# Two graph layers over sorted edges: attention, aggregation, row normalisation

A Trainium2 kernel in raw Bass, and a series of changes to it. Each change is traced through the code, then its result is given.

The kernel sorts the edges by destination and then by source, using one-hot counting on the tensor and vector engines and indirect DMA scatters from the pool queue into `order_dram`. The scalar engine loads the ordered rows back with `load_order` and writes the sorted keys to `sorted_dram` with `store_sorted`. A dense loop over `G` groups of node rows normalises `x` into `x1`, multiplies by `W1` and stores both results, and the loops `by_dst` and `by_src` then gather, aggregate and scatter the rows that have edges. Each engine runs its own instruction stream; `steps` peels the first and last trips and loops over the rest, with buffers such as `xin`, `yout`, `pays` and `idxs` chosen by the step's position. Semaphore counts alone order the engines and the DMAs.

## The inputs

The reference program's inputs, by name, type and shape:

~~~text
x: float32 [50000, 256]
src: int32 [12500]
dst: int32 [12500]
edge_attr_128: float32 [12500, 128]
L0_gnn_Wn: float32 [256, 256]
L0_gnn_bn: float32 [256]
L0_gnn_We: float32 [256, 128]
L0_gnn_be: float32 [256]
L0_gnn_attn: float32 [1, 1, 256]
L1_gnn_W1: float32 [256, 256]
L1_gnn_b1: float32 [256]
L1_gnn_W2: float32 [256, 256]
L1_gnn_b2: float32 [256]
~~~

## The kernel

This version passes the check below. Parts that the changes do not touch are left out, as marked.

~~~python
from contextlib import ExitStack
import concourse.bass as bass
from concourse import mybir
P = 128
D = 256
DE = 128
GT = 4
LO = 256
XW = D + 1
BIG = 1.0e38
SKIP = 100000.0
EPS = 1e-5
SLOPE = 0.01
TINY = 1e-16
ALU = mybir.AluOpType
ACT = mybir.ActivationFunctionType
F32 = mybir.dt.float32
BF16 = mybir.dt.bfloat16
I32 = mybir.dt.int32
DST, SRC = 0, 1
def wait(eng, sem, value):
    if isinstance(value, int) and value <= 0:
        return
    eng.wait_ge(sem, value)
def steps(eng, n, unroll, head, tail, body):
    lo = -(-head // unroll)
    hi = (n - tail) // unroll
    for q in range(lo * unroll):
        body(q, q // unroll, q % unroll)
    with eng.Fori(lo, hi) as m:
        for u in range(unroll):
            body(m * unroll + u, m, u)
    for q in range(hi * unroll, n):
        body(q, q // unroll, q % unroll)
def build(nc, x, src, dst, edge_attr, Wn, bn, We, be, attn, W1, b1, W2, b2, out):
    N = x.shape[0]
    E = src.shape[0]
    T = -(-E // P)
    T = -(-T // GT) * GT
    Q = T // GT
    FT, LT = E // P, E % P
    GN = P * GT
    G = -(-N // GN)
    LP = (N - (G - 1) * GN) // GT
    assert (G - 1) * GN + LP * GT == N and N < 256 * 256 - 1
    PADKEY = float(N)
    HB = -(-(N // LO + 1) // 2)
    assert HB <= P
    EC = 2 * GT
    NEC = FT // EC
    x1_dram = nc.dram_tensor("x1_scratch", [N, D], F32).ap()
    keyrow_dram = [nc.dram_tensor(f"keys_scratch{k}", [T, P], F32).ap() for k in (DST, SRC)]
    order_dram = [nc.dram_tensor(f"order_scratch{k}", [T * P, 3], F32).ap() for k in (DST, SRC)]
    sorted_dram = [nc.dram_tensor(f"sorted_scratch{k}", [T, P], F32).ap() for k in (DST, SRC)]
    with ExitStack() as ctx:
        def sb(name, shape, dt=F32):
            return ctx.enter_context(nc.sbuf_tensor(name, shape, dt))
        def sem(name):
            return ctx.enter_context(nc.semaphore(name))
        def sems(name, n):
            return [sem(f"{name}{i}") for i in range(n)]
        bank = [ctx.enter_context(nc.psum_tensor(f"bank{i}", [P, 512], F32)) for i in range(8)]
        X = sb("X", [P, T, XW])
# ... lines 64 to 156 left out
        s_keyd = sem("key_rows_in_dram")
        s_ea = sems("edge_features_loaded", 4)
        s_eau = sem("edge_features_used")
        s_onehot = sems("onehots", 2)
        s_hist = sem("histogram")
# ... lines 162 to 165 left out
        s_kb = [sems(f"key_spread{k}_", 2) for k in (DST, SRC)]
        s_kbu = sems("key_spread_used", 2)
        s_hT = sems("onehot_turned", 2)
        s_hTc = sems("onehot_turned_copied", 2)
# ... lines 170 to 173 left out
        s_rank = sem("ranks")
        s_scat = [sems(f"order_scattered{k}_", 2) for k in (DST, SRC)]
        s_ord = sem("order_loaded")
        s_ordf = sem("order_rows_ready")
# ... lines 178 to 180 left out
        s_idx = sem("indices_ready")
        s_sortd = sem("sorted_keys_in_dram")
        s_xones = sem("ones_columns")
        s_xg = sem("src_rows_gathered")
        s_idxs = sems("index_columns_staged", 3)
        s_xin = sems("x_loaded", 4)
        s_st1 = sem("x_stats")
        s_sq1 = sem("x_std")
        s_x1 = sem("x1_ready")
        s_x1st = sems("x1_stored", 4)
        s_tp = sem("x1_turned")
        s_tpc = sem("x1_turned_copied")
        s_r = sem("r_ready")
        s_st2 = sem("r_stats")
        s_sq2 = sem("r_std")
        s_nm2 = sem("r_scales")
        s_y = sem("y_ready")
        s_yst = sems("y_stored", 4)
        s_xdot = sem("x_dots")
        s_xdotT = sem("x_dots_turned")
        s_ends = sem("row_ends")
        s_endsT = sem("row_ends_turned")
        s_cs = sem("carries")
        s_csT = sem("carries_turned")
        s_expin = sem("exp_input")
        s_exp = sem("exp_done")
        s_wT = sem("weights_turned")
        s_wc = sem("edge_weights_ready")
        s_kb3 = [sems(f"sorted_spread{k}_", 2) for k in (DST, SRC)]
        s_sel = sems("select_ready", 2)
        s_agg = sems("aggregated", 2)
# ... lines 212 to 227 left out
        s_xd = sems("dst_x_rows_gathered", 2)
        s_xs = sems("src_x1_rows_gathered", 4)
        s_z = sems("neighbour_x1_rows_gathered", 4)
        s_x1sc = sems("x1_scattered", 2)
        s_ysc = [sems(f"y_scattered{k}_", 4) for k in (DST, SRC)]
        s_m = sems("moments", 4)
        s_rc = sems("reciprocals", 4)
        s_den = sems("denominators", 2)
        def wait_apart(eng, sem, value):
            if not isinstance(value, int):
                value = eng.snap(value)
                eng.wait_ge(s_const, 3)
                eng.wait_ge(s_const, 2)
            wait(eng, sem, value)
        def grp(dram, g, parts=P):
            if isinstance(g, int):
                return dram[g * GN:g * GN + parts * GT].rearrange("(p j) d -> p (j d)", j=GT)
            return dram[0:(G - 1) * GN].rearrange("(g p j) d -> p g (j d)", p=P, j=GT)[:, bass.ds(g, 1), :] \
                .rearrange("p a f -> p (a f)")
        def spread(dram, q):
            v = dram.rearrange("(q j) c -> q (j c)", j=GT)
            return v[bass.ds(q, 1), :].rearrange("a f -> (a f)").partition_broadcast(P)
        def counted(m, u, off, n):
            return m * (4 // n) + (u + off) // n
        def in_range(q, lo, hi):
            return not isinstance(q, int) or lo <= q < hi
        def parts(g):
            return LP if isinstance(g, int) and g == G - 1 else P
        def rbank(h_par, p):
            return bank[4 + 2 * h_par + p]
        def full(ap):
            return ap[:].rearrange("p j d -> p (j d)")
        block = ctx.enter_context(nc.Block())
        @block.sync
        def _(sp):
            for w, t in ((Wn, 0), (W1, 1), (W2, 2)):
                sp.dma_start(xin[t][:, 0:2, :], w.rearrange("(b p) k -> p b k", b=2)).then_inc(s_w, 16)
            sp.dma_start(yout[0][:, 0, :].rearrange("p (b k) -> p b k", b=2),
                         We.rearrange("(b p) k -> p b k", b=2)).then_inc(s_w, 16)
            sp.wait_ge(s_const, 1)
            for k, key in ((DST, dst), (SRC, src)):
                sp.dma_start(keyrow_i[k][0:FT, :], key[0:FT * P].rearrange("(t p) -> t p", p=P)).then_inc(s_krow, 16)
                sp.dma_start(keyrow_i[k][FT:FT + 1, 0:LT],
                             key[FT * P:E].rearrange("(a p) -> a p", a=1)).then_inc(s_krow, 16)
            with nc.allow_non_contiguous_dma(reason="256 weights of the attention vector and biases as columns"):
                sp.dma_start(attn_c[:], attn.rearrange("a h (b p) -> p (a h b)", b=2)).then_inc(s_small, 16)
                sp.dma_start(bsum_c[:, 0, :], bn.rearrange("(b p) -> p b", b=2)).then_inc(s_small, 16)
                sp.dma_start(bsum_c[:, 1, :], be.rearrange("(b p) -> p b", b=2)).then_inc(s_small, 16)
            for i, b in enumerate((bn, b1, b2)):
                sp.dma_start(bias32[:, i, :], b.partition_broadcast(3)).then_inc(s_small, 16)
            sp.wait_ge(s_wt, 3)
            sp.wait_ge(s_vu, 1)
            def features(c, m, u):
                wait_apart(sp, s_eau, EC * (c - 3))
                v = edge_attr[0:NEC * EC * P].rearrange("(c t p) d -> p c t d", p=P, t=EC)
                sp.dma_start(full(xin[u]).rearrange("p (t d) -> p t d", d=DE),
                             v[:, bass.ds(c, 1)].rearrange("p a t d -> p (a t) d")).then_inc(s_ea[u], 16)
            steps(sp, NEC, 4, 4, 0, features)
            c = NEC
            for t in range(NEC * EC, FT + 1):
                rows = P if t < FT else LT
                sp.wait_ge(s_eau, EC * (c - 3))
                sp.dma_start(xin[c % 4][0:rows, 0, 0:DE], edge_attr[t * P:t * P + rows]).then_inc(s_ea[c % 4], 16)
                c += 1
            for k in (DST, SRC):
                sp.wait_ge(s_keyd, 32)
                def load(q, m, u):
                    wait_apart(sp, s_kbu[k], q - 1)
                    if k == SRC and isinstance(q, int) and q < 2:
                        sp.wait_ge(s_kbu[DST], Q)
                    sp.dma_start(full(kB[u]), spread(keyrow_dram[k], q)).then_inc(s_kb[k][u], 16)
                steps(sp, Q, 2, 2, 0, load)
            sp.wait_ge(s_eau, FT + 1)
            def dense(g, m, u):
                last = isinstance(g, int) and g == G - 1
                if not isinstance(g, int) or g < G:
                    n = LP if last else P
                    wait_apart(sp, s_tp, 2 * (g - 4) + 2)
                    wait_apart(sp, s_x1st[u], 16 * m)
                    sp.dma_start(full(xin[u])[0:n], grp(x, g, n)).then_inc(s_xin[u], 16)
                if not isinstance(g, int) or 2 <= g < G + 2:
                    h, hu = g - 2, (u - 2) % 4
                    n = LP if isinstance(h, int) and h == G - 1 else P
                    wait_apart(sp, s_x1, GT * h + GT)
                    sp.dma_start(grp(x1_dram, h, n), full(xin[hu])[0:n]).then_inc(s_x1st[hu], 16)
                if not isinstance(g, int) or g >= 4:
                    h, hu = g - 4, u
                    n = LP if isinstance(h, int) and h == G - 1 else P
                    wait_apart(sp, s_y, GT * h + GT)
                    sp.dma_start(grp(out, h, n), full(yout[hu])[0:n]).then_inc(s_yst[hu], 16)
            steps(sp, G + 4, 4, 4, 6, dense)
            sp.wait_ge(s_sortd, 32)
            for k in (DST, SRC):
                def load3(q, m, u):
                    if k == SRC and isinstance(q, int) and q < 2:
                        sp.wait_ge(s_sel[DST], Q)
                    if k == DST and isinstance(q, int) and q < 2:
                        sp.wait_ge(s_kbu[SRC], Q)
                    wait_apart(sp, s_sel[k], q - 1)
                    sp.dma_start(full(kB[u]), spread(sorted_dram[k], q)).then_inc(s_kb3[k][u], 16)
                steps(sp, Q, 2, 2, 0, load3)
        @block.gpsimd
        def _(pool):
            g = nc.gpsimd
            for k in (DST, SRC):
                last = g.memset(keyrow_i[k][:], N)
# ... lines 334 to 342 left out
            last.then_inc(s_const, 1)
            pool.wait_ge(s_const, 2)
            g.affine_select(out=ident[:], in_=ident[:], compare_op=ALU.not_equal, fill=1.0, base=0,
                            pattern=[[-1, P]], channel_multiplier=1)
# ... lines 347 to 356 left out
            staged = [0, 0, 0]
            def stage(role, idx, h, slot):
                g.tensor_copy(idxs[:, role, slot, :], idx[:, bass.ds(GT * h, GT)]).then_inc(s_idxs[role], 1)
                wait_apart(pool, s_idxs[role], staged[role] + h + 1)
            def at(role, slot, j):
                return bass.IndirectOffsetOnAxis(ap=idxs[:, role, slot, j:j + 1], axis=0)
            def gather(dst_ap, table, where, s):
                g.indirect_dma_start(out=dst_ap, out_offset=None, in_=table, in_offset=where).then_inc(s, 16)
            def scatter(table, src_ap, where, s):
                g.indirect_dma_start(out=table, out_offset=where, in_=src_ap, in_offset=None,
                                     bounds_check=N - 1, oob_is_err=False).then_inc(s, 16)
            def scatter_order(k):
                pool.wait_ge(s_rank, k + 1)
                for u in range(2 * k):
                    pool.wait_ge(s_scat[DST][u], 16 * GT * len(range(u, Q, 2)))
                def group(q, m, u):
                    wait_apart(pool, s_scat[k][u], 16 * GT * m)
                    g.tensor_copy(pays[:, u], pay[:, bass.ds(q * GT, GT), :])
                    stage(0, rank_i[k], q, u)
                    for j in range(GT):
                        g.indirect_dma_start(out=order_dram[k], out_offset=at(0, u, j), in_=pays[:, u, j, :],
                                             in_offset=None).then_inc(s_scat[k][u], 16)
                steps(pool, Q, 2, 2, 0, group)
                staged[0] += Q
            scatter_order(DST)
            pool.wait_ge(s_idx, 1)
            pool.wait_ge(s_xones, 1)
            for t in range(T):
                gather(X[:, t, 0:D], x, bass.IndirectOffsetOnAxis(ap=idx_src[DST][:, t:t + 1], axis=0), s_xg)
            scatter_order(SRC)
            for u in range(2):
                pool.wait_ge(s_scat[SRC][u], 16 * GT * len(range(u, Q, 2)))
            for u in range(4):
                pool.wait_ge(s_x1st[u], 16 * len(range(u, G, 4)))
                pool.wait_ge(s_yst[u], 16 * len(range(u, G, 4)))
            def by_dst(q, m, u):
                known = isinstance(q, int)
                if not known or q < Q:
                    wait_apart(pool, s_hst, GT * (q - 1))
                    stage(0, idx_dst[DST], q, u % 2)
                    for j in range(GT):
                        gather(xin[u % 2][:, j, :], x, at(0, u % 2, j), s_xd[u % 2])
                if not known or 3 <= q < Q + 3:
                    h, hu = q - 3, (u - 3) % 4
                    wait_apart(pool, s_ey[DST], GT * h + GT)
                    stage(1, idx_out[DST], h, hu)
                    for j in range(GT):
                        scatter(out, yout[hu][:, j, :], at(1, hu, j), s_ysc[DST][hu])
                if not known or 2 <= q < Q + 2:
                    h, hu = q - 2, u % 2
                    wait_apart(pool, s_ex1, GT * h + GT)
                    stage(2, idx_out[DST], h, hu)
                    for j in range(GT):
                        scatter(x1_dram, xin[2 + hu][:, j, :], at(2, hu, j), s_x1sc[hu])
            steps(pool, Q + 3, 4, 4, 4, by_dst)
            staged = [n + Q for n in staged]
            for u in range(2):
                pool.wait_ge(s_x1sc[u], 16 * GT * len(range(u, Q, 2)))
            for u in range(4):
                pool.wait_ge(s_ysc[DST][u], 16 * GT * len(range(u, Q, 4)))
            def by_src(q, m, u):
                known = isinstance(q, int)
                if not known or q < Q:
                    wait_apart(pool, s_tc[SRC], 2 * (q - 3))
                    stage(0, idx_dst[SRC], q, u)
                    for j in range(GT):
                        gather(X[:, GT * u + j, 0:D], x1_dram, at(0, u, j), s_z[u])
                    stage(2, idx_src[SRC], q, u)
                    for j in range(GT):
                        gather(xin[u][:, j, :], x1_dram, at(2, u, j), s_xs[u])
                if not known or 3 <= q < Q + 3:
                    h, hu = q - 3, (u - 3) % 4
                    wait_apart(pool, s_ey[SRC], GT * h + GT)
                    stage(1, idx_out[SRC], h, hu)
                    for j in range(GT):
                        scatter(out, yout[hu][:, j, :], at(1, hu, j), s_ysc[SRC][hu])
            steps(pool, Q + 3, 4, 4, 4, by_src)
            for u in range(4):
                pool.wait_ge(s_ysc[SRC][u], 16 * GT * len(range(u, Q, 4)))
        @block.scalar
        def _(act):
            a = nc.scalar
            def turned_copy(dst_i, src_bank, ready, n_ready, users, copied):
                act.wait_ge(ready, n_ready)
                for s, n in users:
                    wait(act, s, n)
                a.copy(xT[dst_i][:].rearrange("p a b c -> p (a b c)"), src_bank[:, :]).then_inc(copied, 1)
            def root(slot, ready, n, done, rows=P):
                act.wait_ge(ready, n)
                a.activation(std[0:rows, slot, :], mv[0:rows, slot, :, 1], ACT.Sqrt, bias=eps_c[0:rows]).then_inc(done, 1)
            def y_rows(h_par, hu, slot, done, bank_of, rows=P):
                for j in range(GT):
                    a.activation(yout[hu][0:rows, j, :], bank_of(j // 2)[0:rows, (j % 2) * D:(j % 2 + 1) * D],
                                 ACT.Identity, bias=nmr[0:rows, slot, j:j + 1],
                                 scale=rstd[0:rows, slot, j:j + 1]).then_inc(done, 1)
            for k in (DST, SRC):
                act.wait_ge(s_keyf, k + 1)
                act.dma_start(keyrow_dram[k], keyrow_f[k][:]).then_inc(s_keyd, 16)
            for k in (DST, SRC):
                act.wait_ge(s_seed, k + 1)
                def table_copy(q, m, u):
                    for j in range(GT):
                        t = q * GT + j
                        wait(act, s_add[k], t)
                        wait(act, s_look[k], t - 1)
                        a.copy(table[j % 2].rearrange("p b c -> p (b c)"), bank[2][0:HB, :]).then_inc(s_tab[k], 1)
                steps(act, Q, 1, 1, 0, table_copy)
            def load_order(k):
                for u in range(2):
                    act.wait_ge(s_scat[k][u], 16 * GT * len(range(u, Q, 2)))
                act.dma_start(ordrow[:], order_dram[k].rearrange("(t p) c -> t p c", p=P)).then_inc(s_ord, 16)
            def store_sorted(k):
                act.wait_ge(s_ordf, k + 1)
                act.dma_start(sorted_dram[k], krow[k][:]).then_inc(s_sortd, 16)
            load_order(DST)
            store_sorted(DST)
            act.wait_ge(s_vu, 1)
            def dense_copy(h, h_par):
                for p in range(2):
                    turned_copy(2 * h_par + p, bank[p], s_tp, 2 * h + p + 1, [(s_r, 2 * (h - 2) + p + 1)], s_tpc)
            root(0, s_st1, 1, s_sq1)
            root(1, s_st1, 2, s_sq1)
            dense_copy(0, 0)
            def dense(g, m, u):
                if in_range(g, 0, G - 1):
                    dense_copy(g + 1, (u + 1) % 2)
                root(2 + u % 2, s_st2, g + 1, s_sq2, parts(g))
                act.wait_ge(s_nm2, g + 1)
                wait(act, s_yst[u], 16 * m)
                y_rows(u % 2, u, 2 + u % 2, s_y, lambda p: rbank(u % 2, p), parts(g))
                if in_range(g, 0, G - 2):
                    root(u % 2, s_st1, g + 3, s_sq1, parts(g + 2) if isinstance(g, int) else P)
            steps(act, G, 4, 4, 6, dense)
            act.wait_ge(s_idx, 1)
            load_order(SRC)
            act.wait_ge(s_expin, 1)
            a.activation(wrow[:], logit[:], ACT.Exp).then_inc(s_exp, 1)
            store_sorted(SRC)
            def raw(k, q, u, j):
                act.wait_ge(s_agg[k], q * GT + j + 1)
                wait(act, s_an[k], q - 1)
                a.copy(agg[u % 2][:, j, :], bank[2 + j % 2][:, 0:XW]).then_inc(s_raw[k], 1)
            for u in range(4):
                act.wait_ge(s_yst[u], 16 * len(range(u, G, 4)))
            def by_dst(q, m, u):
                def cp_agg(p):
                    if in_range(q, 1, Q + 1):
                        h = q - 1
                        turned_copy(p, bank[p], s_tb[DST], 2 * h + p + 1, [(s_h, 2 * (h - 1) + p + 1)], s_tbc[DST])
                def cp_node(p):
                    if in_range(q, 2, Q + 2):
                        h = q - 2
                        turned_copy(2 + p, bank[p], s_tc[DST], 2 * h + p + 1, [(s_er[DST], 2 * (h - 1) + p + 1)],
                                    s_tcc[DST])
                for j in range(GT):
                    if in_range(q, 0, Q):
                        raw(DST, q, u, j)
                    (cp_agg if j < 2 else cp_node)(j % 2)
                    if j == 1 and in_range(q, 3, Q + 3):
                        root(2 + (u - 3) % 2, s_est[DST], q - 2, s_esq[DST])
                if in_range(q, 3, Q + 3):
                    hu = (u - 3) % 4
                    act.wait_ge(s_enm[DST], q - 2)
                    wait(act, s_ysc[DST][hu], 16 * GT * counted(m, u, -3, 4))
                    y_rows(0, hu, 2 + (u - 3) % 2, s_ey[DST], lambda p: bank[6 + p])
                if in_range(q, 1, Q + 1):
                    root((u - 1) % 2, s_hst2, q, s_hsq)
            steps(act, Q + 3, 4, 8, 4, by_dst)
            for u in range(4):
                act.wait_ge(s_ysc[DST][u], 16 * GT * len(range(u, Q, 4)))
            def by_src(q, m, u):
                def cp(p, node):
                    if in_range(q, 1, Q + 1):
                        h = q - 1
                        ready, done = (s_tc, s_tcc) if node else (s_tb, s_tbc)
                        turned_copy(2 * node + p, bank[node], ready[SRC], 2 * h + p + 1,
                                    [(s_er[SRC], 2 * (h - 1) + p + 1)], done[SRC])
                for j in range(GT):
                    if in_range(q, 0, Q):
                        raw(SRC, q, u, j)
                    cp(j // 2, j % 2)
                    if j == 1 and in_range(q, 2, Q + 2):
                        root(2 + u % 2, s_est[SRC], q - 1, s_esq[SRC])
                if in_range(q, 2, Q + 2):
                    hu = (u - 2) % 4
                    act.wait_ge(s_enm[SRC], q - 1)
                    wait(act, s_ysc[SRC][hu], 16 * GT * counted(m, u, -2, 4))
                    y_rows(0, hu, 2 + u % 2, s_ey[SRC], lambda p: rbank(u % 2, p))
            steps(act, Q + 2, 4, 8, 3, by_src)
        @block.vector
        def _(dve):
            v = nc.vector
            done = [0]
            def then(ins):
                done[0] += 1
                ins.then_inc(s_chain, 1)
                dve.wait_ge(s_chain, done[0])
            def ts(o, i, s1, s2, o0, o1=None):
                return v.tensor_scalar(o, i, s1, s2, o0, o1) if o1 is not None else v.tensor_scalar(o, i, s1, s2, o0)
            def stt(o, i0, s, i1, o0, o1, **kw):
                return v.scalar_tensor_tensor(out=o, in0=i0, scalar=s, in1=i1, op0=o0, op1=o1, **kw)
# ... lines 558 to 593 left out
                then(v.tensor_copy(key_i[:], bank[6 + k][:, 0:T]))
                v.tensor_single_scalar(dig_i[:, 0, :], key_i[:], LO - 1, ALU.bitwise_and)
                then(v.tensor_single_scalar(dig_i[:, 1, :], key_i[:], LO.bit_length() - 1, ALU.arith_shift_right))
                ins = v.tensor_copy(dig_f[k][:], dig_i[:])
                if k == SRC:
                    ins.then_inc(s_dconst, 1)
            then(v.memset(pay[:, FT:T, 2], 0.0))
            def feature_dot(buf, i, t, rows=P):
                f = full(buf)[0:rows, bass.ds(i * DE, DE)]
                stt(f, f, 1.0, u_b[0:rows], ALU.mult, ALU.mult,
                    accum_out=pay[0:rows, bass.ds(t, 1), 2]).then_inc(s_eau, 1)
            def features(c, m, u):
                wait_apart(dve, s_ea[u], 16 * (m + 1))
                with dve.Fori(0, EC) as i:
                    feature_dot(xin[u], i, c * EC + i)
            steps(dve, NEC, 4, 0, 0, features)
            for c, t in enumerate(range(NEC * EC, FT + 1), start=NEC):
                dve.wait_ge(s_ea[c % 4], 16 * (c // 4 + 1))
                feature_dot(xin[c % 4], 0, t, P if t < FT else LT)
            def sort(k):
                if k == SRC:
                    dve.wait_ge(s_add[DST], T)
                with dve.Fori(0, T) as t:
                    ts(onehot_lo[:, bass.ds(t, 1), :].rearrange("p a c -> p (a c)"), iota16[:],
                       dig_f[k][:, 0, bass.ds(t, 1)], None, ALU.is_equal)
                    ts(onehot_hi[:, bass.ds(t, 1), :].rearrange("p a c -> p (a c)"), iota16[:, 0:2 * HB],
# ... lines 620 to 631 left out
                def lookup(t, par):
                    dve.wait_ge(s_look[k], t + 1)
                    stt(bank[5 + par][:, 0:LO], iota_f[:], dig_f[k][:, 0, bass.ds(t, 1)], bank[5 + par][:, 0:LO],
                        ALU.is_equal, ALU.mult, accum_out=found[:, bass.ds(t, 1)]).then_inc(s_found[k], 1)
                def tiles(q, m, u):
                    for j in range(GT):
                        t = q * GT + j
                        dve.wait_ge(s_hT[k], t + 1)
                        wait(dve, s_look[k], t - 1)
                        v.tensor_copy(onehotT[j % 2], bank[3 + j % 2][0:HB, 0:P].bitcast(BF16)
                                      .rearrange("p (b c) -> p b c", b=2)).then_inc(s_hTc[k], 1)
# ... lines 643 to 646 left out
                        if j == GT - 1:
                            ins.then_inc(s_kbu[k], 1)
                        if not (isinstance(t, int) and t == 0):
                            lookup(t - 1, (j - 1) % 2)
                steps(dve, Q, 2, 2, 0, tiles)
                lookup(T - 1, (T - 1) % 2)
                dve.wait_ge(s_found[k], T)
                v.tensor_tensor(rank_i[k][:], earlier[:], found[:], ALU.add).then_inc(s_rank, 1)
            def ordered(k):
# ... lines 656 to 669 left out
                then(v.tensor_tensor(idx_tmp[:], keyc[k][:, 0:T], bank[2][:, 0:T], ALU.is_equal))
                stt(idx_out[k][:], idx_tmp[:], SKIP, keyc[k][:, 0:T], ALU.mult, ALU.add).then_inc(s_idx, 1)
            dve.wait_ge(s_dconst, 4)
            sort(DST)
# ... lines 674 to 677 left out
            def moments(slot, src_of, rows, h):
                for j in range(GT):
                    ins = v.bn_stats(stats[0:rows, slot, j, :], src_of(j))
                ins.then_inc(s_m[slot], 1)
                wait_apart(dve, s_m[slot], h)
                for j in range(GT):
                    ins = v.bn_aggr(mv[0:rows, slot, j, :], stats[0:rows, slot, j, :])
                return ins
            n_m = [0] * 4
            def invert(slot, rows, h):
                v.reciprocal(rstd[0:rows, slot, :], std[0:rows, slot, :]).then_inc(s_rc[slot], 1)
                dve.wait_ge(s_rc[slot], h)
            def scales(slot, rows):
                return stt(nmr[0:rows, slot, :], mv[0:rows, slot, :, 0], -1.0, rstd[0:rows, slot, :], ALU.mult, ALU.mult)
            def normalise(buf, slot, rows, ready):
                for j in range(GT):
                    ts(buf[0:rows, j, :], buf[0:rows, j, :], mv[0:rows, slot, j, 0:1], rstd[0:rows, slot, j:j + 1],
                       ALU.subtract, ALU.mult).then_inc(ready, 1)
            def stats1(g, m, u, off):
                n = parts(g)
                dve.wait_ge(s_xin[(u + off) % 4], 16 * (counted(m, u, off, 4) + 1))
                b = xin[(u + off) % 4]
                moments((u + off) % 2, lambda j: b[0:n, j, :], n, counted(m, u, off, 2) + 1).then_inc(s_st1, 1)
            def norm1(g, m, u, off):
                n = parts(g)
                dve.wait_ge(s_sq1, g + 1)
                invert((u + off) % 2, n, counted(m, u, off, 2) + 1)
                normalise(xin[(u + off) % 4], (u + off) % 2, n, s_x1)
# ... lines 706 to 730 left out
            def x_dot(t, m, u):
                wait(dve, s_xdot, t - 1)
                stt(junk[:, u, :], X[:, bass.ds(t, 1), 0:D].rearrange("p a c -> p (a c)"), 1.0, v_b[:],
                    ALU.mult, ALU.mult, accum_out=xdot[:, bass.ds(t, 1)]).then_inc(s_xdot, 1)
# ... lines 735 to 771 left out
            def select(k, q, m, u, off):
                par = (u + off) % 2
                dve.wait_ge(s_kb3[k][par], 16 * (counted(m, u, off, 2) + 1))
                wait(dve, s_agg[k], GT * (q - 1))
                for j in range(GT):
                    t = q * GT + j
# ... lines 778 to 785 left out
            def scale(k, q, u):
                s = agg[u % 2]
                dve.wait_ge(s_raw[k], GT * q + GT)
                wait(dve, s_tb[k], 2 * q)
                col = s[:, :, D:XW].rearrange("p j c -> p (j c)")
                ts(den[:, 0, :], col, TINY if k == DST else 1.0, None,
# ... lines 792 to 798 left out
            def y_stats(k, h, m, u, off, bank_of):
                slot = 2 + (u + off) % 2
                dve.wait_ge(s_er[k], 2 * h + 2)
                moments(slot, lambda j: bank_of(j // 2)[:, (j % 2) * D:(j % 2 + 1) * D], P,
                        n_m[slot] + counted(m, u, off, 2) + 1).then_inc(s_est[k], 1)
                dve.wait_ge(s_esq[k], h + 1)
                invert(slot, P, n_m[slot] + counted(m, u, off, 2) + 1)
                scales(slot, P).then_inc(s_enm[k], 1)
            dve.wait_ge(s_kb3[DST][0], 16)
            select(DST, 0, 0, 0, 0)
            def by_dst(q, m, u):
                if in_range(q, 0, Q - 1):
                    select(DST, q + 1, m, u, 1)
                if in_range(q, 3, Q + 3):
                    y_stats(DST, q - 3, m, u, -3, lambda p: bank[6 + p])
                if in_range(q, 1, Q + 1):
                    h, par = q - 1, (u - 1) % 2
                    x1 = xin[2 + par]
                    dve.wait_ge(s_xd[par], 16 * GT * (counted(m, u, -1, 2) + 1))
                    wait(dve, s_x1sc[par], 16 * GT * counted(m, u, -1, 2))
                    wait(dve, s_tc[DST], 2 * (h - 1))
                    for j in range(GT):
                        if j % 2 == 0:
# ... lines 822 to 835 left out
            select(SRC, 0, 0, 0, 0)
            def by_src(q, m, u):
                if in_range(q, 0, Q - 1):
                    select(SRC, q + 1, m, u, 1)
                if in_range(q, 2, Q + 2):
                    y_stats(SRC, q - 2, m, u, -2, lambda p: rbank(u % 2, p))
                if in_range(q, 0, Q):
                    scale(SRC, q, u)
            steps(dve, Q + 2, 4, 4, 3, by_src)
        @block.tensor
        def _(pe):
# ... lines 847 to 868 left out
            def zeros(o, **kw):
                return mm(o, zero16[:, 0:HB], zero16[:], skip_group_check=True, **kw)
            def count_tile(o, t):
                for b in range(2):
                    ins = mm(o[:, b * LO:(b + 1) * LO],
                             onehot_hi[:, bass.ds(t, 1), b * HB:(b + 1) * HB].rearrange("p a c -> p (a c)"),
                             onehot_lo[:, bass.ds(t, 1), :].rearrange("p a c -> p (a c)"),
                             start=False, stop=False, skip_group_check=True)
                return ins
            def sort(k):
# ... lines 879 to 891 left out
                def turn(t, par):
                    wait(pe, s_hTc[k], t - 1)
                    o = bank[3 + par][0:HB, 0:P].bitcast(BF16)
                    for b in range(2):
                        ins = tr(o[:, b * P:(b + 1) * P],
                                 onehot_hi[:, bass.ds(t, 1), b * HB:(b + 1) * HB].rearrange("p a c -> p (a c)"),
                                 ident16[:])
                    ins.then_inc(s_hT[k], 1)
                def tiles(q, m, u):
                    for j in range(GT):
# ... lines 902 to 906 left out
                        pe.wait_ge(s_hTc[k], t + 1)
                        wait(pe, s_found[k], t - 1)
                        for b in range(2):
                            ins = mm(bank[5 + j % 2][:, 0:LO], onehotT[j % 2][:, b, :], table[j % 2][:, b, :],
# ... lines 911 to 915 left out
            def ordered(k):
                pe.wait_ge(s_ordf, k + 1)
                tr(bank[0][:, 0:T], krow[k][:], ident[0:T, 0:T])
                tr(bank[1][:, 0:T], tmp_r[:], ident[0:T, 0:T]).then_inc(s_ordt, 1)
                pe.wait_ge(s_keyc, k + 1)
                mm(bank[2][:, 0:T], downshift[:], keyc[k][:, 0:T], start=True, stop=False)
                mm(bank[2][:, 0:T], firstlast[:], keyc[k][:, 1:T + 1], start=False, stop=True)
                mm(bank[3][:, 0:T], lastrow[:], keyc[k][:, 0:T], start=True, stop=True).then_inc(s_next, 1)
# ... lines 924 to 928 left out
            def turn_pair(o, buf, p, n=P):
                for jj in range(2):
                    for c in range(2):
                        at = (2 * jj + c) * P
                        ins = tr(o[:, at:at + n], buf[0:n, 2 * p + jj, c * P:(c + 1) * P], ident[0:n, 0:n])
                return ins
            def products(o, terms, bias, n=P):
                for jj in range(2):
                    to = o[0:n, jj * D:(jj + 1) * D]
                    mm(to, ones16[:, 0:n], bias16[:, bias, :], start=True, stop=False)
                    for i, (buf, w) in enumerate(terms):
                        for c in range(2):
                            ins = mm(to, buf[:, jj, c, 0:n], w[:, c, :], start=False,
                                     stop=i == len(terms) - 1 and c == 1)
                return ins
            def turn(h, hu, p):
                pe.wait_ge(s_x1, GT * h + 2 * p + 2)
                wait(pe, s_tpc, 2 * (h - 1) + p + 1)
                turn_pair(bank[p], xin[hu], p, parts(h)).then_inc(s_tp, 1)
            def product(h, par, p):
                pe.wait_ge(s_tpc, 2 * h + p + 1)
                wait(pe, s_y, GT * (h - 2) + 2 * p + 2)
                products(rbank(par, p), [(xT[2 * par + p], w1T)], 1, parts(h)).then_inc(s_r, 1)
            turn(0, 0, 0)
            turn(0, 0, 1)
            def dense(g, m, u):
                product(g, u % 2, 0)
                if in_range(g, 0, G - 1):
                    turn(g + 1, (u + 1) % 4, 0)
                    turn(g + 1, (u + 1) % 4, 1)
                product(g, u % 2, 1)
# ... lines 960 to 975 left out
            def aggregate(k, q, m, u, j):
# ... lines 977 to 980 left out
                if k == SRC and j == 0:
                    pe.wait_ge(s_z[u], 16 * GT * (m + 1))
                wait(pe, s_raw[k], t - 1)
                rows = X[:, bass.ds(t, 1), :].rearrange("p a c -> p (a c)") if k == DST else X[:, GT * u + j, :]
                ins = mm(o, sel[u % 2][:, j, :], rows, start=True, stop=first)
                if not first:
                    wait(pe, s_raw[k], t)
                    before = agg[u % 2][:, j - 1, :] if j else agg[(u - 1) % 2][:, GT - 1, :]
                    ins = mm(o, csel[u % 2][:, j, :], before, start=False, stop=True)
                ins.then_inc(s_agg[k], 1)
            def turn_sums(k, h, p, b, users):
                pe.wait_ge(s_an[k], h + 1)
                for s, n in users:
                    wait(pe, s, n)
                turn_pair(bank[b], aggn, p).then_inc(s_tb[k], 1)
            pe.wait_ge(s_xg, 16 * T)
            pe.wait_ge(s_wc, 1)
            pe.wait_ge(s_y, GT * G)
            def by_dst(q, m, u):
                def agg_(j):
                    if in_range(q, 0, Q):
                        aggregate(DST, q, m, u, j)
                def turn_b(p):
                    if in_range(q, 1, Q + 1):
                        turn_sums(DST, q - 1, p, p, [(s_tcc[DST], 2 * (q - 3) + p + 1)])
                def turn_c(p):
                    if in_range(q, 2, Q + 2):
                        h = q - 2
                        pe.wait_ge(s_ex1, GT * h + 2 * p + 2)
                        if in_range(q, 1, Q + 1):
                            pe.wait_ge(s_tbc[DST], 2 * (q - 1) + p + 1)
                        else:
                            pe.wait_ge(s_tcc[DST], 2 * (h - 1) + p + 1)
                        turn_pair(bank[p], xin[2 + u % 2], p).then_inc(s_tc[DST], 1)
                def prod_b(p):
                    if in_range(q, 1, Q + 1):
                        h = q - 1
                        pe.wait_ge(s_tbc[DST], 2 * h + p + 1)
                        wait(pe, s_hst, GT * (h - 1) + 2 * p + 2)
                        products(bank[4 + p], [(xT[p], wnT)], 0).then_inc(s_h, 1)
                def prod_c(p):
                    if in_range(q, 2, Q + 2):
                        h = q - 2
                        pe.wait_ge(s_tcc[DST], 2 * h + p + 1)
                        wait(pe, s_ey[DST], GT * (h - 1) + 2 * p + 2)
                        products(bank[6 + p], [(xT[2 + p], w1T)], 1).then_inc(s_er[DST], 1)
                agg_(0)
# ... lines 1028 to 1040 left out
            pe.wait_ge(s_ey[DST], GT * Q)
            def by_src(q, m, u):
                def turn_x(p):
                    if in_range(q, 1, Q + 1):
                        h = q - 1
                        pe.wait_ge(s_xs[(u - 1) % 4], 16 * GT * (counted(m, u, -1, 4) + 1))
                        wait(pe, s_tcc[SRC], 2 * h + p)
                        turn_pair(bank[1], xin[(u - 1) % 4], p).then_inc(s_tc[SRC], 1)
                def turn_b(p):
                    if in_range(q, 1, Q + 1):
                        turn_sums(SRC, q - 1, p, 0, [(s_tbc[SRC], 2 * (q - 1) + p)])
                for j in range(GT):
                    if in_range(q, 0, Q):
                        aggregate(SRC, q, m, u, j)
                    (turn_x if j % 2 else turn_b)(j // 2)
                if in_range(q, 1, Q + 1):
                    h = q - 1
                    for p in range(2):
                        pe.wait_ge(s_tbc[SRC], 2 * h + p + 1)
                        pe.wait_ge(s_tcc[SRC], 2 * h + p + 1)
                        wait(pe, s_ey[SRC], GT * (h - 2) + 2 * p + 2)
                        products(rbank((u - 1) % 2, p), [(xT[p], w2T), (xT[2 + p], w1T)], 1).then_inc(s_er[SRC], 1)
            steps(pe, Q + 2, 4, 4, 3, by_src)
INPUTS = ["x", "src", "dst", "edge_attr_128", "L0_gnn_Wn", "L0_gnn_bn", "L0_gnn_We", "L0_gnn_be", "L0_gnn_attn",
          "L1_gnn_W1", "L1_gnn_b1", "L1_gnn_W2", "L1_gnn_b2"]
def kernel(**inputs):
# ... lines 1067 to 1071 left out
    for name in INPUTS:
        a = np.ascontiguousarray(inputs[name])
        arrays[f"in_{name}"] = a
        args.append(nc.dram_tensor(f"in_{name}", a.shape, mybir.dt.from_np(a.dtype), kind="ExternalInput").ap())
    out = nc.dram_tensor("out_rows", inputs["x"].shape, F32, kind="ExternalOutput").ap()
# ... lines 1077 to 1080 left out
~~~

## The check

Each version is built for the chip and then run in the instruction-level simulator with its race detector on. The run must end, and the outputs must be finite and agree with the reference within bounds. A version can fail by a data race (a PSUM bank conflict among them), a semaphore race, a deadlock, NaN or inf, wrong values, a read of memory that it has not written, or a refusal by the build. The simulator fills memory that was never written with NaN and refuses most reads of bytes that still belong to an earlier tile.

## Change 1, to the kernel above

~~~diff
--- before.py
+++ after.py
@@ -367,8 +367,6 @@
                                      bounds_check=N - 1, oob_is_err=False).then_inc(s, 16)
             def scatter_order(k):
                 pool.wait_ge(s_rank, k + 1)
-                for u in range(2 * k):
-                    pool.wait_ge(s_scat[DST][u], 16 * GT * len(range(u, Q, 2)))
                 def group(q, m, u):
                     wait_apart(pool, s_scat[k][u], 16 * GT * m)
                     g.tensor_copy(pays[:, u], pay[:, bass.ds(q * GT, GT), :])
~~~

The change drops the loop in `scatter_order` that, for the `SRC` pass, waits for the full counts of both `s_scat[DST]` semaphores. Two things are to be checked: whether every `DST` scatter has finished reading `pays` before the `SRC` pass rewrites it, and whether every `DST` scatter has likewise finished with the role 0 slots of `idxs` before `stage` refills them.

`group` copies into `pays[:, u]`, and its four indirect DMAs (`GT = 4`) read that slot and add 16 each to `s_scat[DST][u]`. Steps 0 and 1 of the `SRC` pass wait for no scatter of their own, since `16 * GT * m` is 0. Ahead of them stands `pool.wait_ge(s_idx, 1)`. `s_idx` first rises on `idx_out[DST]`, computed from `keyc` and `bank[2]`, and the tensor engine writes `bank[2]` after `pe.wait_ge(s_ordf, k + 1)`, from the sorted rows.

Those rows reach the chip through `load_order(DST)`, which first waits for `16 * GT * len(range(u, Q, 2))` on both `s_scat[DST]` semaphores. These are the counts the removed loop named, so every read of `pays` has ended.

Role 0 of `idxs` gives the same scatters their offsets, `at(0, u, j)`, and a DMA with its full count has used them. The gathers in between index with `idx_src[DST]`, not `idxs`. `staged[0]` is `Q` by then, so `stage` waits for `Q + h + 1`. Both buffers are free for refilling.

Verdict: it passes the check.

Result: the version passed the check.

## Change 2, to the kernel above

~~~diff
--- before.py
+++ after.py
@@ -316,8 +316,8 @@
                     wait_apart(sp, s_y, GT * h + GT)
                     sp.dma_start(grp(out, h, n), full(yout[hu])[0:n]).then_inc(s_yst[hu], 16)
             steps(sp, G + 4, 4, 4, 6, dense)
-            sp.wait_ge(s_sortd, 32)
             for k in (DST, SRC):
+                sp.wait_ge(s_sortd, 16 * (k + 1))
                 def load3(q, m, u):
                     if k == SRC and isinstance(q, int) and q < 2:
                         sp.wait_ge(s_sel[DST], Q)
@@ -376,7 +376,7 @@
                     for j in range(GT):
                         g.indirect_dma_start(out=order_dram[k], out_offset=at(0, u, j), in_=pays[:, u, j, :],
                                              in_offset=None).then_inc(s_scat[k][u], 16)
-                steps(pool, Q, 2, 2, 0, group)
+                steps(pool, Q, 2, 0, 0, group)
                 staged[0] += Q
             scatter_order(DST)
             pool.wait_ge(s_idx, 1)
@@ -521,7 +521,7 @@
                     y_rows(0, hu, 2 + (u - 3) % 2, s_ey[DST], lambda p: bank[6 + p])
                 if in_range(q, 1, Q + 1):
                     root((u - 1) % 2, s_hst2, q, s_hsq)
-            steps(act, Q + 3, 4, 8, 4, by_dst)
+            steps(act, Q + 3, 4, 4, 4, by_dst)
             for u in range(4):
                 act.wait_ge(s_ysc[DST][u], 16 * GT * len(range(u, Q, 4)))
             def by_src(q, m, u):
@@ -542,7 +542,7 @@
                     act.wait_ge(s_enm[SRC], q - 1)
                     wait(act, s_ysc[SRC][hu], 16 * GT * counted(m, u, -2, 4))
                     y_rows(0, hu, 2 + u % 2, s_ey[SRC], lambda p: rbank(u % 2, p))
-            steps(act, Q + 2, 4, 8, 3, by_src)
+            steps(act, Q + 2, 4, 4, 3, by_src)
         @block.vector
         def _(dve):
             v = nc.vector
~~~

The change splits the wait on `s_sortd` into 16 before the `DST` loads and 32 before the `SRC` loads, and peels fewer steps from `group` and the scalar `by_dst` and `by_src`. Two things are to be checked: whether `s_sortd` at 16 can come only from the `DST` store, and whether the newly looped steps wait for the same counts as when peeled, zeros included.

`store_sorted(k)` issues `act.dma_start(sorted_dram[k], krow[k][:]).then_inc(s_sortd, 16)`. The scalar queue issues it for `DST` before its dense loop and for `SRC` after the `Exp`, both on one semaphore. The waits between the two, on `s_idx`, `s_scat[SRC]`, `s_expin` and `s_ordf` among others, name no count of `s_sortd`.

The Trainium skill's DMA page says a DMA's 16 arrives as separate increments, and that two DMAs sharing a semaphore can have the later one's early increments fill the earlier one's count. The sync engine reaches `sp.wait_ge(s_sortd, 16 * (k + 1))` with `k` 0 only after its dense loop, when the `SRC` store may be adding. That store is not ordered after the wait, so 16 does not prove `sorted_dram[DST]` landed before `load3` reads it.

The peels do no harm. Scalar steps 4 to 7 give `counted(m, u, -3, 4)` as 0, 0, 0, 1 and `counted(m, u, -2, 4)` as 0, 0, 1, 1, as when peeled. `group` at `m` 0 waits for zero. The semaphore race on `s_sortd` remains.

Verdict: it fails with a semaphore race.

Result: the version failed with a semaphore race.

~~~text
SemaphoreRace: Activation (I-2477) increments semaphore 152:sorted_keys_in_dram from 16 to 32 and is not ordered after SP (I-401)'s wait for it >= 16, which can be met by Activation (I-2191) (incremented it to 16) and also by this update: on hardware the wait may pass after either.
~~~

## Change 3, to the kernel above

~~~diff
--- before.py
+++ after.py
@@ -603,8 +603,8 @@
                 stt(f, f, 1.0, u_b[0:rows], ALU.mult, ALU.mult,
                     accum_out=pay[0:rows, bass.ds(t, 1), 2]).then_inc(s_eau, 1)
             def features(c, m, u):
-                wait_apart(dve, s_ea[u], 16 * (m + 1))
-                with dve.Fori(0, EC) as i:
+                dve.wait_ge(s_ea[u], 16 * (m + 1))
+                for i in range(EC):
                     feature_dot(xin[u], i, c * EC + i)
             steps(dve, NEC, 4, 0, 0, features)
             for c, t in enumerate(range(NEC * EC, FT + 1), start=NEC):
~~~

The change replaces `wait_apart` on `s_ea[u]` with a plain `wait_ge` in the vector `features`, and unrolls its inner `Fori` over `EC` tiles in Python. Two things are to be checked: whether the register-valued wait alone holds every `feature_dot` until `xin[u]` is loaded, and whether the unrolled calls address the same `xin[u]` slices and `pay` columns with the same `s_eau` increments.

`dve.wait_ge(s_ea[u], 16 * (m + 1))` stands on the vector queue ahead of the dots it guards, and its target is never below 16. The sync engine adds 16 to `s_ea[u]` per chunk. From chunk 4 on it first waits for `s_eau` at `EC * (c - 3)`, which is all eight dots of chunk `c - 4`. Two loads into one `xin[u]` are therefore never in flight together, and the count means that chunk `c` has landed whole. The `s_const` waits inside `wait_apart` say nothing about `xin`. The loads themselves follow `sp.wait_ge(s_wt, 3)` and `sp.wait_ge(s_vu, 1)`.

`EC` is `2 * GT`, so 8, and the Python loop passes `i` from 0 to 7, giving slices `bass.ds(i * DE, DE)` of the same buffer. The column `c * EC + i` keeps `c` as the loop's value and adds the same offset.

Each dot writes its own slice and its own `pay` column and adds 1 to `s_eau`. A chunk still adds 8, and with the remaining tiles the total is still `FT + 1`, the count the sync engine waits for.

Verdict: it passes the check.

Result: the version passed the check.

## Change 4, to the kernel above

~~~diff
--- before.py
+++ after.py
@@ -376,7 +376,7 @@
                     for j in range(GT):
                         g.indirect_dma_start(out=order_dram[k], out_offset=at(0, u, j), in_=pays[:, u, j, :],
                                              in_offset=None).then_inc(s_scat[k][u], 16)
-                steps(pool, Q, 2, 2, 0, group)
+                steps(pool, Q, 2, 0, 0, group)
                 staged[0] += Q
             scatter_order(DST)
             pool.wait_ge(s_idx, 1)
@@ -521,7 +521,7 @@
                     y_rows(0, hu, 2 + (u - 3) % 2, s_ey[DST], lambda p: bank[6 + p])
                 if in_range(q, 1, Q + 1):
                     root((u - 1) % 2, s_hst2, q, s_hsq)
-            steps(act, Q + 3, 4, 8, 4, by_dst)
+            steps(act, Q + 3, 4, 4, 4, by_dst)
             for u in range(4):
                 act.wait_ge(s_ysc[DST][u], 16 * GT * len(range(u, Q, 4)))
             def by_src(q, m, u):
@@ -542,7 +542,7 @@
                     act.wait_ge(s_enm[SRC], q - 1)
                     wait(act, s_ysc[SRC][hu], 16 * GT * counted(m, u, -2, 4))
                     y_rows(0, hu, 2 + u % 2, s_ey[SRC], lambda p: rbank(u % 2, p))
-            steps(act, Q + 2, 4, 8, 3, by_src)
+            steps(act, Q + 2, 4, 4, 3, by_src)
         @block.vector
         def _(dve):
             v = nc.vector
~~~

The change peels no leading steps from the pool's `group` loop, and four instead of eight from the scalar engine's `by_dst` and `by_src`. Two things are to be checked: whether `group` may start inside the loop with a register-valued wait of zero on `s_scat[k][u]`, and whether steps 4 to 7 of the scalar loops compute the same ranges and wait counts, including `s_ysc`, as when peeled.

With `head` 0, `steps` starts its loop at `m` 0, and `wait_apart` compares `s_scat[k][u]` with a register holding 0, which passes at once. That is right if slots `u` of `pays` and of role 0 in `idxs` are unused. In the `DST` pass no scatter precedes step 0. In the `SRC` pass `scatter_order` first waits for `16 * GT * len(range(u, Q, 2))` on both `s_scat[DST]` semaphores. From `m` 1 on, `64 * m` covers the earlier groups of the slot.

Scalar steps 4 to 7 now run with `m` 1. A looped `q` makes every `in_range` true, and the peeled tests were true too: 4 exceeds every lower bound, and the tails of 4 and 3 end both loops at `Q - 2` or earlier.

For `s_ysc`, `counted(m, u, -3, 4)` gives 0, 0, 0, 1 for `h` 1 to 4 in `by_dst`, and `counted(m, u, -2, 4)` gives 0, 0, 1, 1 for `h` 2 to 5 in `by_src`. Each equals `h // 4`, the earlier uses of `yout[hu]`. A zero passes immediately, as the skipped wait did.

Verdict: it passes the check.

Result: the version passed the check.

## Change 5, to the kernel above

~~~diff
--- before.py
+++ after.py
@@ -316,8 +316,8 @@
                     wait_apart(sp, s_y, GT * h + GT)
                     sp.dma_start(grp(out, h, n), full(yout[hu])[0:n]).then_inc(s_yst[hu], 16)
             steps(sp, G + 4, 4, 4, 6, dense)
-            sp.wait_ge(s_sortd, 32)
             for k in (DST, SRC):
+                sp.wait_ge(s_sortd, 16 * (k + 1))
                 def load3(q, m, u):
                     if k == SRC and isinstance(q, int) and q < 2:
                         sp.wait_ge(s_sel[DST], Q)
@@ -521,7 +521,7 @@
                     y_rows(0, hu, 2 + (u - 3) % 2, s_ey[DST], lambda p: bank[6 + p])
                 if in_range(q, 1, Q + 1):
                     root((u - 1) % 2, s_hst2, q, s_hsq)
-            steps(act, Q + 3, 4, 8, 4, by_dst)
+            steps(act, Q + 3, 4, 4, 4, by_dst)
             for u in range(4):
                 act.wait_ge(s_ysc[DST][u], 16 * GT * len(range(u, Q, 4)))
             def by_src(q, m, u):
~~~

The change waits for `s_sortd` at 16 before the `DST` loads and 32 before the `SRC` loads, and peels four instead of eight leading steps from the scalar `by_dst`. Two things are to be checked: whether `s_sortd` at 16 means that all of `sorted_dram[DST]` has landed, and whether steps 4 to 7 of `by_dst` keep their wait counts, `s_ysc[DST]` included, inside the loop.

One semaphore serves two stores. `store_sorted(DST)` runs on the scalar queue before `act.wait_ge(s_vu, 1)`, `store_sorted(SRC)` after the `Exp`, and each adds 16 to `s_sortd`. Between them the scalar block waits for dense-loop counts, `s_idx`, the `SRC` scatters, `s_expin` and `s_ordf` at 2. It does not wait for the first store's completion.

`sp.wait_ge(s_sortd, 16 * (k + 1))` asks for 16 when `k` is `DST`. By the Trainium skill's DMA page, each SDMA engine that a DMA uses posts its own +1 and only the full count of a DMA shows that its data landed. With the second store adding to the same semaphore, 16 may be part `DST` and part `SRC`. The second store's rise to 32 is not ordered after this wait, so `load3` may read `sorted_dram[DST]` too early.

The scalar `by_dst` is not at fault. In steps 4 to 7 `counted(m, u, -3, 4)` is 0, 0, 0, 1, the earlier uses of `yout[1]`, `yout[2]`, `yout[3]` and `yout[0]`, whether `m` is a register or an integer. The split wait is a semaphore race.

Verdict: it fails with a semaphore race.

Result: the version failed with a semaphore race.

~~~text
SemaphoreRace: Activation (I-2537) increments semaphore 152:sorted_keys_in_dram from 16 to 32 and is not ordered after SP (I-401)'s wait for it >= 16, which can be met by Activation (I-2251) (incremented it to 16) and also by this update: on hardware the wait may pass after either.
~~~

## Change 6, on top of change 1

~~~diff
--- before.py
+++ after.py
@@ -374,7 +374,7 @@
                     for j in range(GT):
                         g.indirect_dma_start(out=order_dram[k], out_offset=at(0, u, j), in_=pays[:, u, j, :],
                                              in_offset=None).then_inc(s_scat[k][u], 16)
-                steps(pool, Q, 2, 2, 0, group)
+                steps(pool, Q, 2, 0, 0, group)
                 staged[0] += Q
             scatter_order(DST)
             pool.wait_ge(s_idx, 1)
@@ -382,8 +382,6 @@
             for t in range(T):
                 gather(X[:, t, 0:D], x, bass.IndirectOffsetOnAxis(ap=idx_src[DST][:, t:t + 1], axis=0), s_xg)
             scatter_order(SRC)
-            for u in range(2):
-                pool.wait_ge(s_scat[SRC][u], 16 * GT * len(range(u, Q, 2)))
             for u in range(4):
                 pool.wait_ge(s_x1st[u], 16 * len(range(u, G, 4)))
                 pool.wait_ge(s_yst[u], 16 * len(range(u, G, 4)))
~~~

The change peels no leading steps from the pool's `group` loop and drops the wait for the full `s_scat[SRC]` counts after `scatter_order(SRC)`. Two things are to be checked: whether the first pass of `group` finds its `pays` and `idxs` slots free with a wait of zero, and whether all `SRC` order scatters have read their `idxs` offsets before `by_dst` stages role 0 again.

With `head` 0 the first pass of `group` waits for `s_scat[k][u]` at 0. For `DST` no scatter has used the slots. For `SRC`, `pool.wait_ge(s_idx, 1)` comes first, and the sorted rows behind `s_idx` come from `load_order(DST)`, which waits for both full `s_scat[DST]` counts. The slots are free.

Let `n` be `len(range(0, Q, 2))`. The last `SRC` group on slot 0 waits for `16 * GT * m`, which is `64 * (n - 1)`, stages its offsets, and issues four scatters that take `s_scat[SRC][0]` to `64 * n`. The pool no longer waits for that last 64. The waits on `s_x1st` and `s_yst` count dense stores, and the scalar engine's `load_order(SRC)`, which does await the scatters, stands after its dense loop.

`by_dst` at `q` 0 skips its `s_hst` wait, whose value is -4, and `stage(0, idx_dst[DST], q, u % 2)` writes `idxs[:, 0, 0, :]`. Those are the offsets the last scatters may still read, since issuing them does not complete them. Slot 1 has the same gap at `q` 1, reached later. This is a data race on `idxs`.

Verdict: it fails with a data race.

Result: the version failed with a data race.

~~~text
RaceCondition: Single-core race (core 0)
WRITE(idxs) without proper synchronization with prior op READ(idxs) that updates order_scattered1_0 to 784, but this WRITE only waited on order_scattered1_0 >= 768.
Prior Instruction I-991 :  PL DMACopy out=[dt.float32@order_scratch1_set:[[3, 12800], [1, 3]]] in=[dt.float32@pays_set:[[24, 128], [1, 3]], dt.int32@idxs_set:[[48, 128], [1, 1]], R[Pool_last_index_989]] queue=qPoolDynamic mode=Copy oob_is_err=True cce_op=AluOpType.bypass single_packet=False ant_dge_precooked=False  update:S[order_scattered1_0]+=16
Current Instruction I-1009 :  PL TensorCopy wait:S[y_stored3]>=384 out=[dt.int32@idxs_set:[[48, 128], [1, 4]]] in=[dt.int32@idx_dst0_set:[[100, 128], [1, 4]]]  update:S[index_columns_staged0]++1
~~~

## Change 7, on top of change 4

~~~diff
--- before.py
+++ after.py
@@ -399,9 +399,9 @@
                 if not known or 3 <= q < Q + 3:
                     h, hu = q - 3, (u - 3) % 4
                     wait_apart(pool, s_ey[DST], GT * h + GT)
-                    stage(1, idx_out[DST], h, hu)
+                    stage(1, idx_out[DST], h, hu % 2)
                     for j in range(GT):
-                        scatter(out, yout[hu][:, j, :], at(1, hu, j), s_ysc[DST][hu])
+                        scatter(out, yout[hu][:, j, :], at(1, hu % 2, j), s_ysc[DST][hu])
                 if not known or 2 <= q < Q + 2:
                     h, hu = q - 2, u % 2
                     wait_apart(pool, s_ex1, GT * h + GT)
@@ -418,12 +418,12 @@
                 known = isinstance(q, int)
                 if not known or q < Q:
                     wait_apart(pool, s_tc[SRC], 2 * (q - 3))
-                    stage(0, idx_dst[SRC], q, u)
+                    stage(0, idx_dst[SRC], q, u % 2)
                     for j in range(GT):
-                        gather(X[:, GT * u + j, 0:D], x1_dram, at(0, u, j), s_z[u])
-                    stage(2, idx_src[SRC], q, u)
+                        gather(X[:, GT * u + j, 0:D], x1_dram, at(0, u % 2, j), s_z[u])
+                    stage(2, idx_src[SRC], q, u % 2)
                     for j in range(GT):
-                        gather(xin[u][:, j, :], x1_dram, at(2, u, j), s_xs[u])
+                        gather(xin[u][:, j, :], x1_dram, at(2, u % 2, j), s_xs[u])
                 if not known or 3 <= q < Q + 3:
                     h, hu = q - 3, (u - 3) % 4
                     wait_apart(pool, s_ey[SRC], GT * h + GT)
~~~

The change makes role 1 in the pool's `by_dst`, and roles 0 and 2 in its `by_src`, alternate between two `idxs` slots instead of four. Two things are to be checked: whether the scatters of group `h - 2` have read their role 1 offsets before `by_dst` restages that slot, and whether the gathers of group `q - 2` have read theirs before `by_src` restages roles 0 and 2.

In `by_dst` the scatters of group `h` read role 1 offsets and add 64 to `s_ysc[DST][h % 4]`. Before restaging, the pool waits for `s_ey[DST]` at `GT * h + GT`. The scalar engine raises that after awaiting `s_ysc[DST][hu]` for `h // 4` groups, so up to group `h - 4`. With `hu % 2` the slot's last reader is group `h - 2`, counted on another semaphore.

Take `h = Q - 1`, pool step `Q + 2`, where the `s_ey` wait is the only one before `stage`. Group `Q - 3` scattered in step `Q`, and its semaphore has been awaited only up to group `Q - 7`. The vector engine's last `s_x1sc` wait covers scatters issued in step `Q - 1`, before these. `stage(1, ...)` therefore overwrites `idxs` while group `Q - 3` may still read it: a data race.

`by_src` holds a second fault. At `q` 2 the value `2 * (q - 3)` is negative, so roles 0 and 2 are restaged with no wait for group 0's gathers. The pool reaches it only after `by_dst`.

Verdict: it fails with a data race.

Result: the version failed with a data race.

~~~text
RaceCondition: Single-core race (core 0)
WRITE(idxs) without proper synchronization with prior op READ(idxs) that updates y_scattered0_2 to 336, but this WRITE only waited on y_scattered0_2 >= 320.
Prior Instruction I-1479 :  PL DMACopy out=[dt.float32@out_rows_set:[[256, 50000], [1, 256]]] in=[dt.float32@yout2_set:[[1024, 128], [1, 256]], dt.int32@idxs_set+16:[[48, 128], [1, 1]], R[Pool_val_49999_1477]] queue=qPoolDynamic mode=Copy oob_is_err=False cce_op=AluOpType.bypass single_packet=False ant_dge_precooked=False  update:S[y_scattered0_2]+=16
Current Instruction I-1535 :  PL TensorCopy wait:S[edge_y_ready0]>=100 out=[dt.int32@idxs_set+16:[[48, 128], [1, 4]]] in=[dt.int32@idx_out0_set+96:[[100, 128], [1, 4]]]  update:S[index_columns_staged1]++1
~~~
